# Reworked schedule for the final batch tile: spread-out work of the tile before it, and a chunk-by-chunk pipeline for the pair columns in the tail

A Trainium2 kernel in raw Bass, reviewed for correctness before it was run.

## The reference

~~~python
import numpy as np
import jax
import jax.numpy as jnp
def _softmax(x, axis=-1):
    return jax.nn.softmax(x, axis=axis)
def _gelu(x):
    return jax.nn.gelu(x, approximate=True)
def _silu(x):
    return jax.nn.silu(x)
def _sigmoid(x):
    return jax.nn.sigmoid(x)
def _layernorm(x, axis=-1, eps=1e-05):
    m = jnp.mean(x, axis=axis, keepdims=True)
    v = jnp.var(x, axis=axis, keepdims=True)
    return (x - m) / jnp.sqrt(v + eps)
def _scatter_add(tgt, idx, src, axis=0):
    return tgt.at[idx].add(src)
def _segment_sum(src, seg, n):
    return jax.ops.segment_sum(src, seg, n)
kernel_name = 'mk_dlrm_tower_d1_rec_r8_3b22b2'
def setup_inputs(seed: int=0):
    np.random.seed(seed)
    _w = jnp.asarray
    def _rec_inputs():
        import jax
        import jax.numpy as jnp
        _tk = jax.random.key(seed)
        dense_ctx = jax.random.normal(jax.random.fold_in(_tk, 190), (2048, 16), jnp.float32)
        ids = jnp.stack([jax.random.randint(jax.random.fold_in(_tk, 200 + f), (2048,), 0, v, jnp.int32) for f, v in enumerate([1000, 12500, 1250, 125000, 12500, 1000, 1000, 12500, 1250, 12500, 1250, 12500, 12500, 12500, 1250, 1000, 12500, 12500, 1000, 1000, 1000, 1000, 1000, 1000, 1000, 1000, 1000])], axis=1)
        tbl_0 = 0.05 * jax.random.normal(jax.random.fold_in(_tk, 500 + 0), (1000, 128), jnp.float32)
        tbl_1 = 0.05 * jax.random.normal(jax.random.fold_in(_tk, 500 + 1), (12500, 128), jnp.float32)
        tbl_2 = 0.05 * jax.random.normal(jax.random.fold_in(_tk, 500 + 2), (1250, 128), jnp.float32)
        tbl_3 = 0.05 * jax.random.normal(jax.random.fold_in(_tk, 500 + 3), (125000, 128), jnp.float32)
        tbl_4 = 0.05 * jax.random.normal(jax.random.fold_in(_tk, 500 + 4), (12500, 128), jnp.float32)
        tbl_5 = 0.05 * jax.random.normal(jax.random.fold_in(_tk, 500 + 5), (1000, 128), jnp.float32)
        tbl_6 = 0.05 * jax.random.normal(jax.random.fold_in(_tk, 500 + 6), (1000, 128), jnp.float32)
        tbl_7 = 0.05 * jax.random.normal(jax.random.fold_in(_tk, 500 + 7), (12500, 128), jnp.float32)
        tbl_8 = 0.05 * jax.random.normal(jax.random.fold_in(_tk, 500 + 8), (1250, 128), jnp.float32)
        tbl_9 = 0.05 * jax.random.normal(jax.random.fold_in(_tk, 500 + 9), (12500, 128), jnp.float32)
        tbl_10 = 0.05 * jax.random.normal(jax.random.fold_in(_tk, 500 + 10), (1250, 128), jnp.float32)
        tbl_11 = 0.05 * jax.random.normal(jax.random.fold_in(_tk, 500 + 11), (12500, 128), jnp.float32)
        tbl_12 = 0.05 * jax.random.normal(jax.random.fold_in(_tk, 500 + 12), (12500, 128), jnp.float32)
        tbl_13 = 0.05 * jax.random.normal(jax.random.fold_in(_tk, 500 + 13), (12500, 128), jnp.float32)
        tbl_14 = 0.05 * jax.random.normal(jax.random.fold_in(_tk, 500 + 14), (1250, 128), jnp.float32)
        tbl_15 = 0.05 * jax.random.normal(jax.random.fold_in(_tk, 500 + 15), (1000, 128), jnp.float32)
        tbl_16 = 0.05 * jax.random.normal(jax.random.fold_in(_tk, 500 + 16), (12500, 128), jnp.float32)
        tbl_17 = 0.05 * jax.random.normal(jax.random.fold_in(_tk, 500 + 17), (12500, 128), jnp.float32)
        tbl_18 = 0.05 * jax.random.normal(jax.random.fold_in(_tk, 500 + 18), (1000, 128), jnp.float32)
        tbl_19 = 0.05 * jax.random.normal(jax.random.fold_in(_tk, 500 + 19), (1000, 128), jnp.float32)
        tbl_20 = 0.05 * jax.random.normal(jax.random.fold_in(_tk, 500 + 20), (1000, 128), jnp.float32)
        tbl_21 = 0.05 * jax.random.normal(jax.random.fold_in(_tk, 500 + 21), (1000, 128), jnp.float32)
        tbl_22 = 0.05 * jax.random.normal(jax.random.fold_in(_tk, 500 + 22), (1000, 128), jnp.float32)
        tbl_23 = 0.05 * jax.random.normal(jax.random.fold_in(_tk, 500 + 23), (1000, 128), jnp.float32)
        tbl_24 = 0.05 * jax.random.normal(jax.random.fold_in(_tk, 500 + 24), (1000, 128), jnp.float32)
        tbl_25 = 0.05 * jax.random.normal(jax.random.fold_in(_tk, 500 + 25), (1000, 128), jnp.float32)
        tbl_26 = 0.05 * jax.random.normal(jax.random.fold_in(_tk, 500 + 26), (1000, 128), jnp.float32)
        _rk = jax.random.fold_in(_tk, 7)
        W_top1 = 0.0161733 * jax.random.normal(jax.random.fold_in(_tk, 801), (3823, 512), jnp.float32)
        W_top2 = 0.0441942 * jax.random.normal(jax.random.fold_in(_tk, 802), (512, 256), jnp.float32)
        W_top3 = 0.0625 * jax.random.normal(jax.random.fold_in(_tk, 803), (256, 1), jnp.float32)
        b_top1 = jnp.zeros((512,), jnp.float32)
        b_top2 = jnp.zeros((256,), jnp.float32)
        return (dense_ctx, ids, tbl_0, tbl_1, tbl_2, tbl_3, tbl_4, tbl_5, tbl_6, tbl_7, tbl_8, tbl_9, tbl_10, tbl_11, tbl_12, tbl_13, tbl_14, tbl_15, tbl_16, tbl_17, tbl_18, tbl_19, tbl_20, tbl_21, tbl_22, tbl_23, tbl_24, tbl_25, tbl_26, W_top1, b_top1, W_top2, b_top2, W_top3)
    dense_ctx, ids, tbl_0, tbl_1, tbl_2, tbl_3, tbl_4, tbl_5, tbl_6, tbl_7, tbl_8, tbl_9, tbl_10, tbl_11, tbl_12, tbl_13, tbl_14, tbl_15, tbl_16, tbl_17, tbl_18, tbl_19, tbl_20, tbl_21, tbl_22, tbl_23, tbl_24, tbl_25, tbl_26, W_top1, b_top1, W_top2, b_top2, W_top3 = _rec_inputs()
    def _L0_rec_setup():
        import jax, jax.numpy as jnp
        import numpy as np
        NUM_FEATURES = 27
        FEATURE_DIM = 128
        BATCH = 2048
        _TRIU_I, _TRIU_J = np.triu_indices(NUM_FEATURES, k=1)
        key = jax.random.key(seed)
        embeddings = jax.random.normal(key, (BATCH, NUM_FEATURES, FEATURE_DIM), dtype=jnp.float32)
        return {'embeddings': embeddings}
    _L0_rec_all = _L0_rec_setup()
    _L0_rec_in = {k: v for k, v in _L0_rec_all.items() if k in ()}
    del _L0_rec_all
    return {'dense_ctx': dense_ctx, 'ids': ids, 'tbl_0': tbl_0, 'tbl_1': tbl_1, 'tbl_2': tbl_2, 'tbl_3': tbl_3, 'tbl_4': tbl_4, 'tbl_5': tbl_5, 'tbl_6': tbl_6, 'tbl_7': tbl_7, 'tbl_8': tbl_8, 'tbl_9': tbl_9, 'tbl_10': tbl_10, 'tbl_11': tbl_11, 'tbl_12': tbl_12, 'tbl_13': tbl_13, 'tbl_14': tbl_14, 'tbl_15': tbl_15, 'tbl_16': tbl_16, 'tbl_17': tbl_17, 'tbl_18': tbl_18, 'tbl_19': tbl_19, 'tbl_20': tbl_20, 'tbl_21': tbl_21, 'tbl_22': tbl_22, 'tbl_23': tbl_23, 'tbl_24': tbl_24, 'tbl_25': tbl_25, 'tbl_26': tbl_26, 'W_top1': W_top1, 'b_top1': b_top1, 'W_top2': W_top2, 'b_top2': b_top2, 'W_top3': W_top3}
def reference(dense_ctx, ids, tbl_0, tbl_1, tbl_2, tbl_3, tbl_4, tbl_5, tbl_6, tbl_7, tbl_8, tbl_9, tbl_10, tbl_11, tbl_12, tbl_13, tbl_14, tbl_15, tbl_16, tbl_17, tbl_18, tbl_19, tbl_20, tbl_21, tbl_22, tbl_23, tbl_24, tbl_25, tbl_26, W_top1, b_top1, W_top2, b_top2, W_top3):
    import jax
    import jax.numpy as jnp
    def _L0_rec_ref(embeddings):
        import jax, jax.numpy as jnp
        import numpy as np
        NUM_FEATURES = 27
        FEATURE_DIM = 128
        BATCH = 2048
        _TRIU_I, _TRIU_J = np.triu_indices(NUM_FEATURES, k=1)
        B = embeddings.shape[0]
        interactions = jnp.einsum('bfd,bgd->bfg', embeddings, embeddings)
        flat_interactions = interactions[:, _TRIU_I, _TRIU_J]
        flat_embeddings = embeddings.reshape(B, -1)
        return jnp.concatenate([flat_embeddings, flat_interactions], axis=1)
    e = jnp.stack([tbl_0[ids[:, 0]], tbl_1[ids[:, 1]], tbl_2[ids[:, 2]], tbl_3[ids[:, 3]], tbl_4[ids[:, 4]], tbl_5[ids[:, 5]], tbl_6[ids[:, 6]], tbl_7[ids[:, 7]], tbl_8[ids[:, 8]], tbl_9[ids[:, 9]], tbl_10[ids[:, 10]], tbl_11[ids[:, 11]], tbl_12[ids[:, 12]], tbl_13[ids[:, 13]], tbl_14[ids[:, 14]], tbl_15[ids[:, 15]], tbl_16[ids[:, 16]], tbl_17[ids[:, 17]], tbl_18[ids[:, 18]], tbl_19[ids[:, 19]], tbl_20[ids[:, 20]], tbl_21[ids[:, 21]], tbl_22[ids[:, 22]], tbl_23[ids[:, 23]], tbl_24[ids[:, 24]], tbl_25[ids[:, 25]], tbl_26[ids[:, 26]]], axis=1)
    z = _L0_rec_ref(e)
    z = z.reshape(z.shape[0], -1)
    h = jnp.concatenate([z, dense_ctx], axis=1)
    h = jnp.maximum(h @ W_top1 + b_top1, 0.0)
    h = jnp.maximum(h @ W_top2 + b_top2, 0.0)
    y = h @ W_top3
    return y
_drawn_inputs = setup_inputs
def setup_inputs(seed=0):
    import zlib
    import numpy as np
    out = dict(_drawn_inputs(seed))
    spreads = {'b_top1': (0.0, 0.1), 'b_top2': (0.0, 0.1)}
    factors = {}
    for name, (base, spread) in spreads.items():
        noise = np.random.default_rng([zlib.crc32(name.encode()), seed]).standard_normal(out[name].shape)
        drawn = base * np.exp(spread * noise) if base else spread * noise
        out[name] = jnp.asarray(drawn.astype(out[name].dtype))
    for name, factor in factors.items():
        out[name] = (out[name] * factor).astype(out[name].dtype)
    return out
~~~

## The kernel before

This version passed the check below.

~~~python
import concourse.bass as bass
from concourse import mybir
from contextlib import ExitStack
def dlrm_tower_kernel(nc, dense_ctx, ids, tables, w_top1, b_top1, w_top2, b_top2, w_top3, out):
    fp32 = mybir.dt.float32
    fp32r = mybir.dt.float32r
    i32 = mybir.dt.int32
    ALU = mybir.AluOpType
    ACT = mybir.ActivationFunctionType
    P = 128
    BATCH, NF = ids.shape
    D = tables[0].shape[1]
    NCTX = dense_ctx.shape[1]
    K1, H1 = w_top1.shape
    H2 = w_top2.shape[1]
    TILES = BATCH // P
    NPAIR = NF * (NF - 1) // 2
    NCOL = NPAIR + NCTX + 1
    assert D == P and K1 == NF * D + NCOL - 1 and H1 == 512 and BATCH % P == 0
    GF = 4
    GROUPS = [list(range(f, min(f + GF, NF))) for f in range(0, NF, GF)]
    NG = len(GROUPS)
    COL_CHUNKS = [(c, min(P, NCOL - c)) for c in range(0, NCOL, P)]
    NCC = len(COL_CHUNKS)
    FULL = NCOL // P
    REST = NCOL - FULL * P
    K2 = H1 // P
    PER = H1 // H2
    STAGES = 6
    Q = 32
    NJ = P // Q
    GE = NF + 1
    XW = 2 * GE
    QB = 2
    UNITS = Q // QB
    BANKS = 3
    ctx = ExitStack()
    with ctx:
        def sb(name, shape, dt=fp32):
            return ctx.enter_context(nc.sbuf_tensor(name, shape, dt))
        def ps(name, shape):
            return ctx.enter_context(nc.psum_tensor(name, shape, fp32))
        def sem(name):
            return ctx.enter_context(nc.semaphore(name))
        w_hi = sb("w_hi", [P, NF, H1], fp32r)
        w_lo = sb("w_lo", [P, NF, H1], fp32r)
        w_cols = sb("w_cols", [P, NCC, H1])
        w_2 = sb("w_2", [P, K2, H2])
        emb_x = sb("emb_x", [P, 2, P, Q], fp32r)
        emb = sb("emb", [P, NF * D])
        g_buf = sb("g_buf", [P, 2 * Q * XW])
        gram = sb("gram", [P, NF, NF])
        cols = sb("cols", [P, NCOL])
        ctx_rows = sb("ctx_rows", [P, TILES, NCTX])
        cols_t = sb("cols_t", [P, NCC * P])
        h1 = sb("h1", [P, H1])
        h1_t = sb("h1_t", [P, H1])
        h2 = sb("h2", [P, H2])
        b2_rows = sb("b2_rows", [P, H2])
        w3_rows = sb("w3_rows", [P, H2])
        ident = sb("ident", [P, P])
        idx = sb("idx", [P, TILES, NF], i32)
        y = sb("y", [P, TILES])
        g_raw = g_buf[:, 0:Q * XW].rearrange("p (q n) -> p q n", n=XW)
        g_turned = g_buf[:, Q * XW:2 * Q * XW].rearrange("p (n f) -> p n f", f=Q)
        stage = g_buf[:, 0:STAGES * H1].rearrange("p (s n) -> p s n", s=STAGES)
        ps_t = ps("ps_t", [P, 2, GF * P])
        ps_acc = ps("ps_acc", [P, 2, H1])
        ps_gram = ps("ps_gram", [P, BANKS, 512])
        ps_late = ps("ps_late", [P, 512])
        s_ids = sem("s_ids")
        s_ctx = sem("s_ctx")
        s_const = sem("s_const")
        s_w_raw = [sem(f"s_w_raw{s}") for s in range(STAGES)]
        s_w_late = sem("s_w_late")
        s_gather = [sem(f"s_gather{g}") for g in range(NG)]
        s_zero = sem("s_zero")
        s_ident = sem("s_ident")
        s_pads = sem("s_pads")
        s_ones = sem("s_ones")
        s_w_hi = sem("s_w_hi")
        s_w_lo = sem("s_w_lo")
        s_pe_t = sem("s_pe_t")
        s_emb_hi = sem("s_emb_hi")
        s_emb_lo = sem("s_emb_lo")
        s_emb_mm = sem("s_emb_mm")
        s_gram = sem("s_gram")
        s_act_raw = sem("s_act_raw")
        s_dve_raw = sem("s_dve_raw")
        s_turned = sem("s_turned")
        s_sum = sem("s_sum")
        s_cols = sem("s_cols")
        s_cols_t = sem("s_cols_t")
        s_cols_out = sem("s_cols_out")
        s_acc = sem("s_acc")
        s_h1 = sem("s_h1")
        s_h1_t = sem("s_h1_t")
        s_h1_out = sem("s_h1_out")
        s_l2 = sem("s_l2")
        s_h2 = sem("s_h2")
        s_y = sem("s_y")
        s_stored = sem("s_stored")
        def emb_part(part, f):
            return emb_x[:, part, :, f]
        def group_part(part, g):
            return emb_x[:, part, :, GROUPS[g][0]:GROUPS[g][-1] + 1]
        def turned_bank(n, g):
            return ps_t[:, n % 2, 0:GF * P].rearrange("p (b f) -> p b f", f=GF)[:, :, 0:len(GROUPS[g])]
        def gram_weights(q):
            return emb_x[:, 0, NJ * q:NJ * (q + 1), :].rearrange("p j f -> p (j f)")
        def gram_stream(q):
            return emb_x[:, :, NJ * q:NJ * (q + 1), 0:GE].rearrange("p x j f -> p j x f")
        def raw_blocks(t, j, k):
            rows = slice(j * Q, (j + 1) * Q)
            bank = (UNITS * t + k) % BANKS
            source = ps_gram[rows, bank, 0:QB * NJ * XW].rearrange("p (q n) -> p q n", q=QB)
            return g_raw[rows, k * QB:(k + 1) * QB, :], source[:, :, j * XW:(j + 1) * XW]
        block = ctx.enter_context(nc.Block())
        @block.sync
        def _(sp):
            def load_weights(c):
                s = c % STAGES
                if c >= STAGES:
                    sp.wait_ge(s_w_lo, c - STAGES + 1)
                sp.dma_start(stage[:, s, :], w_top1[c * P:(c + 1) * P, :]).then_inc(s_w_raw[s], 16)
            sp.dma_start(idx[:, :, :].rearrange("p t f -> p (t f)"),
                         ids.rearrange("(p t) f -> p (t f)", t=TILES)).then_inc(s_ids, 16)
            for c in range(NF):
                load_weights(c)
            sp.dma_start(w_cols[:, 0:FULL, :], w_top1[NF * D:(NF + FULL) * D, :].rearrange(
                "(c p) n -> p c n", p=P)).then_inc(s_w_late, 16)
            sp.dma_start(w_cols[0:REST - 1, FULL, :], w_top1[(NF + FULL) * D:K1, :]
                         ).then_inc(s_w_late, 16)
            sp.dma_start(w_cols[REST - 1:REST, FULL, :], b_top1.rearrange("(o n) -> o n", o=1)
                         ).then_inc(s_w_late, 16)
            sp.dma_start(w_2[:, :, :], w_top2.rearrange("(k p) n -> p k n", p=P)
                         ).then_inc(s_w_late, 16)
            rows = dense_ctx.rearrange("(q j t) c -> j q (t c)", j=NJ, t=TILES)
            for j in range(NJ):
                sp.dma_start(ctx_rows[j * Q:(j + 1) * Q, :, :].rearrange("p t c -> p (t c)"),
                             rows[j, :, :]).then_inc(s_ctx, 16)
            sp.wait_ge(s_y, TILES)
            sp.dma_start(out.rearrange("(p t) o -> p (t o)", t=TILES),
                         y[:, :]).then_inc(s_stored, 16)
            sp.wait_ge(s_stored, 16)
        @block.gpsimd
        def _(pool):
            pool.memset(ident[:, :], 0.0).then_inc(s_zero, 1)
            pool.wait_ge(s_zero, 1)
            pool.affine_select(out=ident[:, :], in_=ident[:, :], compare_op=ALU.not_equal, fill=1.0,
                               base=0, pattern=[[-1, P]], channel_multiplier=1).then_inc(s_ident, 1)
            pool.wait_ge(s_ids, 16)
            for t in range(TILES):
                for g in range(NG):
                    if t > 0:
                        pool.wait_ge(s_pe_t, NG * (t - 1) + g + 1)
                    for f in GROUPS[g]:
                        pool.indirect_dma_start(
                            out=emb[:, f * D:(f + 1) * D], out_offset=None, in_=tables[f],
                            in_offset=bass.IndirectOffsetOnAxis(ap=idx[:, t, f:f + 1], axis=0)
                        ).then_inc(s_gather[g], 16)
        @block.tensor
        def _(pe):
            def turn_group(t, g):
                n = NG * t + g
                pe.wait_ge(s_gather[g], (t + 1) * 16 * len(GROUPS[g]))
                if n >= 2:
                    pe.wait_ge(s_emb_lo, n - 1)
                for i, f in enumerate(GROUPS[g]):
                    last = pe.transpose(turned_bank(n, g)[:, :, i], emb[:, f * D:(f + 1) * D],
                                        ident[:, :])
                last.then_inc(s_pe_t, 1)
            def multiply(t, f):
                g = f // GF
                if f == 0 and t >= 2:
                    pe.wait_ge(s_h1, t - 1)
                if f == GROUPS[g][0]:
                    pe.wait_ge(s_emb_lo, NG * t + g + 1)
                    if t == 0:
                        pe.wait_ge(s_w_lo, GROUPS[g][-1] + 1)
                acc = ps_acc[:, t % 2, :]
                pe.matmul(acc, emb_part(0, f), w_hi[:, f, :], start=(f == 0), stop=False)
                pe.matmul(acc, emb_part(0, f), w_lo[:, f, :], start=False, stop=False)
                last = pe.matmul(acc, emb_part(1, f), w_hi[:, f, :], start=False, stop=False)
                if f == GROUPS[g][-1]:
                    last.then_inc(s_emb_mm, 1)
            def multiply_group(t, g):
                for f in GROUPS[g]:
                    multiply(t, f)
            def gram_unit(t, k):
                if k == 0:
                    pe.wait_ge(s_emb_lo, NG * t + NG)
                    if t == 0:
                        pe.wait_ge(s_pads, 1)
                n = UNITS * t + k
                if n >= BANKS:
                    m = n - BANKS
                    if m % 2 == 0:
                        pe.wait_ge(s_act_raw, m // 2 + 1)
                    else:
                        pe.wait_ge(s_dve_raw, m // 2 + 1)
                for i in range(QB):
                    q = k * QB + i
                    last = pe.matmul(
                        ps_gram[:, n % BANKS, i * NJ * XW:(i + 1) * NJ * XW],
                        gram_weights(q), gram_stream(q), start=True, stop=True)
                last.then_inc(s_gram, 1)
            def turn_columns(t):
                pe.wait_ge(s_cols, t + 1)
                if t > 0:
                    pe.wait_ge(s_h2, t)
                if t == 0:
                    pe.wait_ge(s_ones, 1)
                for n, (c, k) in enumerate(COL_CHUNKS):
                    turned = ps_late[0:k, n * P:(n + 1) * P].rearrange("p (q j) -> p j q", j=NJ)
                    last = pe.transpose(turned, cols[:, c:c + k], ident[:, :])
                last.then_inc(s_cols_t, 1)
            def multiply_columns(t):
                pe.wait_ge(s_cols_out, t + 1)
                if t == 0:
                    pe.wait_ge(s_w_late, 64)
                for n, (c, k) in enumerate(COL_CHUNKS):
                    last = pe.matmul(ps_acc[:, t % 2, :], cols_t[0:k, n * P:(n + 1) * P],
                                     w_cols[0:k, n, :], start=False, stop=(n == NCC - 1))
                last.then_inc(s_acc, 1)
            def turn_h1(t):
                pe.wait_ge(s_h1, t + 1)
                for k in range(K2):
                    last = pe.transpose(ps_late[:, k * P:(k + 1) * P], h1[:, k * P:(k + 1) * P],
                                        ident[:, :])
                last.then_inc(s_h1_t, 1)
            def layer_2(t):
                pe.wait_ge(s_h1_out, t + 1)
                for k in range(K2):
                    last = pe.matmul(ps_late[:, 0:H2], h1_t[:, k * P:(k + 1) * P], w_2[:, k, :],
                                     start=(k == 0), stop=(k == K2 - 1))
                last.then_inc(s_l2, 1)
            BEFORE_UNIT = [2, 1, 1, 0, 1, 1, 0, 1, 1, 0, 1, 1, 0, 1, 0, 0]
            assert len(BEFORE_UNIT) == UNITS and sum(BEFORE_UNIT) == NF - 4 * GF
            pe.wait_ge(s_ident, 1)
            turn_group(0, 0)
            turn_group(0, 1)
            for t in range(TILES):
                multiply_group(t, 0)
                turn_group(t, 2)
                multiply_group(t, 1)
                turn_group(t, 3)
                multiply_group(t, 2)
                if t > 0:
                    turn_columns(t - 1)
                turn_group(t, 4)
                if t > 0:
                    multiply_columns(t - 1)
                multiply_group(t, 3)
                turn_group(t, 5)
                if t > 0:
                    turn_h1(t - 1)
                turn_group(t, 6)
                f = 4 * GF
                for k in range(UNITS):
                    for _ in range(BEFORE_UNIT[k]):
                        multiply(t, f)
                        f += 1
                    gram_unit(t, k)
                    if t + 1 < TILES and k in (8, 12):
                        turn_group(t + 1, (k - 8) // 4)
                if t > 0:
                    layer_2(t - 1)
            t = TILES - 1
            turn_columns(t)
            multiply_columns(t)
            turn_h1(t)
            layer_2(t)
        @block.scalar
        def _(act):
            def split_weights(c):
                act.wait_ge(s_w_raw[c % STAGES], 16 * (c // STAGES + 1))
                act.activation(w_hi[:, c, :], stage[:, c % STAGES, :],
                               ACT.Copy).then_inc(s_w_hi, 1)
            def split_group(t, g):
                n = NG * t + g
                act.wait_ge(s_pe_t, n + 1)
                if t > 0:
                    act.wait_ge(s_emb_mm, n - NG + 1)
                    act.wait_ge(s_gram, UNITS * t)
                act.activation(group_part(0, g), turned_bank(n, g),
                               ACT.Copy).then_inc(s_emb_hi, 1)
            def take_columns(t):
                act.wait_ge(s_cols_t, t + 1)
                if t > 0:
                    act.wait_ge(s_acc, t)
                act.activation(cols_t[:, 0:FULL * P], ps_late[:, 0:FULL * P], ACT.Copy)
                act.activation(cols_t[0:REST, FULL * P:NCC * P], ps_late[0:REST, FULL * P:NCC * P],
                               ACT.Copy).then_inc(s_cols_out, 1)
            def relu_h1(t):
                act.wait_ge(s_acc, t + 1)
                if t > 0:
                    act.wait_ge(s_h1_t, t)
                act.activation(h1[:, :], ps_acc[:, t % 2, :], ACT.Relu).then_inc(s_h1, 1)
            def take_h1(t):
                act.wait_ge(s_h1_t, t + 1)
                if t > 0:
                    act.wait_ge(s_l2, t)
                act.activation(h1_t[:, :], ps_late[:, :], ACT.Copy).then_inc(s_h1_out, 1)
            def take_blocks(t, k):
                act.wait_ge(s_gram, UNITS * t + k + 1)
                if k == 0:
                    if t == 0:
                        act.wait_ge(s_w_lo, NF)
                    else:
                        act.wait_ge(s_turned, t)
                for j in range(NJ):
                    target, source = raw_blocks(t, j, k)
                    last = act.activation(target, source, ACT.Copy)
                last.then_inc(s_act_raw, 1)
            act.dma_start(b2_rows[:, :], b_top2.partition_broadcast(P)).then_inc(s_const, 16)
            act.dma_start(w3_rows[:, :],
                          w_top3.rearrange("k o -> (k o)").partition_broadcast(P)
                          ).then_inc(s_const, 16)
            for t in range(TILES):
                for g in range(NG):
                    if t == 0:
                        for c in GROUPS[g]:
                            split_weights(c)
                    split_group(t, g)
                    if t > 0 and g == 3:
                        take_columns(t - 1)
                    if t > 0 and g == 4:
                        relu_h1(t - 1)
                    if t > 0 and g == 5:
                        take_h1(t - 1)
                for k in range(0, UNITS, 2):
                    take_blocks(t, k)
            take_columns(TILES - 1)
            relu_h1(TILES - 1)
            take_h1(TILES - 1)
        @block.vector
        def _(dve):
            def split_weights(c):
                dve.wait_ge(s_w_hi, c + 1)
                dve.tensor_tensor(w_lo[:, c, :], stage[:, c % STAGES, :],
                                  w_hi[:, c, :].bitcast(fp32),
                                  ALU.subtract).then_inc(s_w_lo, 1)
            def split_group(t, g):
                n = NG * t + g
                dve.wait_ge(s_emb_hi, n + 1)
                dve.tensor_tensor(group_part(1, g), turned_bank(n, g),
                                  group_part(0, g).bitcast(fp32),
                                  ALU.subtract).then_inc(s_emb_lo, 1)
            def take_blocks(t, k):
                dve.wait_ge(s_gram, UNITS * t + k + 1)
                if t == 0 and k == 1:
                    dve.wait_ge(s_w_lo, NF)
                for j in range(NJ):
                    target, source = raw_blocks(t, j, k)
                    last = dve.tensor_copy(target, source)
                last.then_inc(s_dve_raw, 1)
            def turn_blocks(t):
                dve.wait_ge(s_act_raw, UNITS // 2 * (t + 1))
                dve.wait_ge(s_dve_raw, UNITS // 2 * (t + 1))
                dve.transpose(g_turned.rearrange("p n f -> p (n f)"),
                              g_raw.rearrange("p q n -> p n q")).then_inc(s_turned, 1)
            def add_parts(t):
                dve.wait_ge(s_turned, t + 1)
                dve.tensor_tensor(gram[:, :, :], g_turned[:, 0:NF, 0:NF],
                                  g_turned[:, GE:GE + NF, 0:NF], ALU.add).then_inc(s_sum, 1)
            def pack_pairs(t, f_from, f_to):
                if f_from == 0:
                    dve.wait_ge(s_sum, t + 1)
                    if t == 0:
                        dve.wait_ge(s_ctx, 16 * NJ)
                    else:
                        dve.wait_ge(s_cols_t, t)
                    dve.tensor_copy(cols[:, NPAIR:NPAIR + NCTX], ctx_rows[:, t, :])
                for f in range(f_from, f_to):
                    c = f * (NF - 1) - f * (f - 1) // 2
                    last = dve.tensor_tensor(cols[:, c:c + NF - 1 - f], gram[:, f + 1:NF, f],
                                             g_turned[:, GE + f, f + 1:NF], ALU.add)
                if f_to == NF - 1:
                    last.then_inc(s_cols, 1)
            def layer_3(t):
                if t == 0:
                    dve.wait_ge(s_const, 32)
                dve.wait_ge(s_l2, t + 1)
                dve.tensor_tensor(h2[:, :], ps_late[:, 0:H2], b2_rows[:, :],
                                  ALU.add).then_inc(s_h2, 1)
                dve.wait_ge(s_h2, t + 1)
                dve.scalar_tensor_tensor(out=h2[:, :], in0=h2[:, :], scalar=0.0,
                                         in1=w3_rows[:, :], op0=ALU.max, op1=ALU.mult,
                                         accum_out=y[:, t:t + 1]).then_inc(s_y, 1)
            dve.memset(emb_x[:, :, :, NF:Q].bitcast(fp32), 0.0).then_inc(s_pads, 1)
            dve.memset(cols[:, NCOL - 1:NCOL], 1.0).then_inc(s_ones, 1)
            for t in range(TILES):
                for g in range(NG):
                    if t == 0:
                        for c in GROUPS[g]:
                            split_weights(c)
                    split_group(t, g)
                    if t > 0:
                        if g == 0:
                            turn_blocks(t - 1)
                        if g == 1:
                            add_parts(t - 1)
                            pack_pairs(t - 1, 0, 10)
                        if g == 2:
                            pack_pairs(t - 1, 10, NF - 1)
                            if t > 1:
                                layer_3(t - 2)
                for k in range(1, UNITS, 2):
                    take_blocks(t, k)
            t = TILES - 1
            turn_blocks(t)
            add_parts(t)
            layer_3(t - 1)
            pack_pairs(t, 0, NF - 1)
            layer_3(t)
N_TABLES = 27
_INS = (["dense_ctx", "ids"] + [f"tbl_{i}" for i in range(N_TABLES)]
        + ["W_top1", "b_top1", "W_top2", "b_top2", "W_top3"])
def kernel(**inputs):
    import numpy as np
    import concourse.bacc as bacc
    from concourse.bass_utils import run_bass_kernel_spmd
    nc = bacc.Bacc("TRN2", target_bir_lowering=False, num_devices=1)
    arrays, aps = {}, {}
    for name in _INS:
        a = np.ascontiguousarray(inputs[name])
        arrays[f"in_{name}"] = a
        aps[name] = nc.dram_tensor(f"in_{name}", a.shape, mybir.dt.from_np(a.dtype),
                                   kind="ExternalInput").ap()
    batch = inputs["ids"].shape[0]
    out = nc.dram_tensor("out", (batch, 1), mybir.dt.float32, kind="ExternalOutput").ap()
    dlrm_tower_kernel(nc, aps["dense_ctx"], aps["ids"], [aps[f"tbl_{i}"] for i in range(N_TABLES)],
                      aps["W_top1"], aps["b_top1"], aps["W_top2"], aps["b_top2"], aps["W_top3"], out)
    r = run_bass_kernel_spmd(nc, [arrays], core_ids=[0])
    return r.results[0]["out"]
~~~

## The change

The last of the 16 batch tiles gets its own schedule, because nothing follows it to hide its serial tail. On TensorE its embedding transposes come early, and its top-layer multiplies, together with the remaining stages of tile 14, are spread between the gram units. After the gram units, the pair columns are handled as three chunks: VectorE signals when a chunk's columns are packed, TensorE transposes that chunk into its own free gram bank, ScalarE copies it out, and TensorE multiplies it. Trips 0 to 14 keep their previous schedule.

~~~diff
--- before.py
+++ after.py
@@ -23,8 +23,10 @@
     COL_CHUNKS = [(c, min(P, NCOL - c)) for c in range(0, NCOL, P)]
     NCC = len(COL_CHUNKS)
     FULL = NCOL // P
     REST = NCOL - FULL * P
+    CHUNK_ENDS = [max(f for f in range(NF) if f * (NF - 1) - f * (f - 1) // 2 < (n + 1) * P)
+                  for n in range(FULL)]
     K2 = H1 // P
     PER = H1 // H2
     STAGES = 6
     Q = 32
@@ -204,25 +206,41 @@
                     last = pe.matmul(
                         ps_gram[:, n % BANKS, i * NJ * XW:(i + 1) * NJ * XW],
                         gram_weights(q), gram_stream(q), start=True, stop=True)
                 last.then_inc(s_gram, 1)
+            def turn_chunk(n, out):
+                c, k = COL_CHUNKS[n]
+                turned = out[0:k, :].rearrange("p (q j) -> p j q", j=NJ)
+                return pe.transpose(turned, cols[:, c:c + k], ident[:, :])
+            def multiply_chunk(t, n):
+                k = COL_CHUNKS[n][1]
+                return pe.matmul(ps_acc[:, t % 2, :], cols_t[0:k, n * P:(n + 1) * P],
+                                 w_cols[0:k, n, :], start=False, stop=(n == NCC - 1))
             def turn_columns(t):
                 pe.wait_ge(s_cols, t + 1)
                 if t > 0:
                     pe.wait_ge(s_h2, t)
                 if t == 0:
                     pe.wait_ge(s_ones, 1)
-                for n, (c, k) in enumerate(COL_CHUNKS):
-                    turned = ps_late[0:k, n * P:(n + 1) * P].rearrange("p (q j) -> p j q", j=NJ)
-                    last = pe.transpose(turned, cols[:, c:c + k], ident[:, :])
+                for n in range(NCC):
+                    last = turn_chunk(n, ps_late[:, n * P:(n + 1) * P])
                 last.then_inc(s_cols_t, 1)
+            def turn_last_columns(t):
+                pe.wait_ge(s_h2, t)
+                for n in range(NCC):
+                    pe.wait_ge(s_cols, t + 1 + n)
+                    turn_chunk(n, ps_gram[:, n, 0:P]).then_inc(s_cols_t, 1)
             def multiply_columns(t):
                 pe.wait_ge(s_cols_out, t + 1)
                 if t == 0:
                     pe.wait_ge(s_w_late, 64)
-                for n, (c, k) in enumerate(COL_CHUNKS):
-                    last = pe.matmul(ps_acc[:, t % 2, :], cols_t[0:k, n * P:(n + 1) * P],
-                                     w_cols[0:k, n, :], start=False, stop=(n == NCC - 1))
+                for n in range(NCC):
+                    last = multiply_chunk(t, n)
+                last.then_inc(s_acc, 1)
+            def multiply_last_columns(t):
+                for n in range(NCC):
+                    pe.wait_ge(s_cols_out, t + 1 + n)
+                    last = multiply_chunk(t, n)
                 last.then_inc(s_acc, 1)
             def turn_h1(t):
                 pe.wait_ge(s_h1, t + 1)
                 for k in range(K2):
@@ -239,9 +257,9 @@
             assert len(BEFORE_UNIT) == UNITS and sum(BEFORE_UNIT) == NF - 4 * GF
             pe.wait_ge(s_ident, 1)
             turn_group(0, 0)
             turn_group(0, 1)
-            for t in range(TILES):
+            for t in range(TILES - 1):
                 multiply_group(t, 0)
                 turn_group(t, 2)
                 multiply_group(t, 1)
                 turn_group(t, 3)
@@ -261,15 +279,35 @@
                     for _ in range(BEFORE_UNIT[k]):
                         multiply(t, f)
                         f += 1
                     gram_unit(t, k)
-                    if t + 1 < TILES and k in (8, 12):
+                    if k in (8, 12):
                         turn_group(t + 1, (k - 8) // 4)
                 if t > 0:
                     layer_2(t - 1)
             t = TILES - 1
-            turn_columns(t)
-            multiply_columns(t)
+            todo = list(range(NF))
+            def multiply_next(count):
+                for _ in range(count):
+                    multiply(t, todo.pop(0))
+            for g, count in ((2, 4), (3, 2), (4, 2), (5, 1), (6, 1)):
+                turn_group(t, g)
+                multiply_next(count)
+            for k in range(UNITS):
+                if k == 2:
+                    turn_columns(t - 1)
+                if k == 6:
+                    multiply_columns(t - 1)
+                if k == 10:
+                    turn_h1(t - 1)
+                if k == 14:
+                    layer_2(t - 1)
+                if k in (3, 5, 8, 9, 12, 13):
+                    multiply_next(1)
+                gram_unit(t, k)
+            multiply_next(len(todo))
+            turn_last_columns(t)
+            multiply_last_columns(t)
             turn_h1(t)
             layer_2(t)
         @block.scalar
         def _(act):
@@ -291,8 +329,14 @@
                     act.wait_ge(s_acc, t)
                 act.activation(cols_t[:, 0:FULL * P], ps_late[:, 0:FULL * P], ACT.Copy)
                 act.activation(cols_t[0:REST, FULL * P:NCC * P], ps_late[0:REST, FULL * P:NCC * P],
                                ACT.Copy).then_inc(s_cols_out, 1)
+            def take_last_columns(t):
+                act.wait_ge(s_acc, t)
+                for n, (c, k) in enumerate(COL_CHUNKS):
+                    act.wait_ge(s_cols_t, t + 1 + n)
+                    act.activation(cols_t[0:k, n * P:(n + 1) * P], ps_gram[0:k, n, 0:P],
+                                   ACT.Copy).then_inc(s_cols_out, 1)
             def relu_h1(t):
                 act.wait_ge(s_acc, t + 1)
                 if t > 0:
                     act.wait_ge(s_h1_t, t)
@@ -316,9 +360,9 @@
             act.dma_start(b2_rows[:, :], b_top2.partition_broadcast(P)).then_inc(s_const, 16)
             act.dma_start(w3_rows[:, :],
                           w_top3.rearrange("k o -> (k o)").partition_broadcast(P)
                           ).then_inc(s_const, 16)
-            for t in range(TILES):
+            for t in range(TILES - 1):
                 for g in range(NG):
                     if t == 0:
                         for c in GROUPS[g]:
                             split_weights(c)
@@ -330,11 +374,22 @@
                     if t > 0 and g == 5:
                         take_h1(t - 1)
                 for k in range(0, UNITS, 2):
                     take_blocks(t, k)
-            take_columns(TILES - 1)
-            relu_h1(TILES - 1)
-            take_h1(TILES - 1)
+            t = TILES - 1
+            for g in range(NG):
+                split_group(t, g)
+            for k in range(0, UNITS, 2):
+                take_blocks(t, k)
+                if k == 4:
+                    take_columns(t - 1)
+                if k == 8:
+                    relu_h1(t - 1)
+                if k == 12:
+                    take_h1(t - 1)
+            take_last_columns(t)
+            relu_h1(t)
+            take_h1(t)
         @block.vector
         def _(dve):
             def split_weights(c):
                 dve.wait_ge(s_w_hi, c + 1)
@@ -375,10 +430,10 @@
                 for f in range(f_from, f_to):
                     c = f * (NF - 1) - f * (f - 1) // 2
                     last = dve.tensor_tensor(cols[:, c:c + NF - 1 - f], gram[:, f + 1:NF, f],
                                              g_turned[:, GE + f, f + 1:NF], ALU.add)
-                if f_to == NF - 1:
-                    last.then_inc(s_cols, 1)
+                    if f == NF - 2 or t == TILES - 1 and f in CHUNK_ENDS:
+                        last.then_inc(s_cols, 1)
             def layer_3(t):
                 if t == 0:
                     dve.wait_ge(s_const, 32)
                 dve.wait_ge(s_l2, t + 1)
@@ -389,9 +444,9 @@
                                          in1=w3_rows[:, :], op0=ALU.max, op1=ALU.mult,
                                          accum_out=y[:, t:t + 1]).then_inc(s_y, 1)
             dve.memset(emb_x[:, :, :, NF:Q].bitcast(fp32), 0.0).then_inc(s_pads, 1)
             dve.memset(cols[:, NCOL - 1:NCOL], 1.0).then_inc(s_ones, 1)
-            for t in range(TILES):
+            for t in range(TILES - 1):
                 for g in range(NG):
                     if t == 0:
                         for c in GROUPS[g]:
                             split_weights(c)
@@ -408,11 +463,25 @@
                                 layer_3(t - 2)
                 for k in range(1, UNITS, 2):
                     take_blocks(t, k)
             t = TILES - 1
+            split_group(t, 0)
+            split_group(t, 1)
+            turn_blocks(t - 1)
+            split_group(t, 2)
+            layer_3(t - 2)
+            split_group(t, 3)
+            add_parts(t - 1)
+            split_group(t, 4)
+            pack_pairs(t - 1, 0, 10)
+            split_group(t, 5)
+            pack_pairs(t - 1, 10, NF - 1)
+            split_group(t, 6)
+            for k in range(1, UNITS, 2):
+                take_blocks(t, k)
+            layer_3(t - 1)
             turn_blocks(t)
             add_parts(t)
-            layer_3(t - 1)
             pack_pairs(t, 0, NF - 1)
             layer_3(t)
 N_TABLES = 27
 _INS = (["dense_ctx", "ids"] + [f"tbl_{i}" for i in range(N_TABLES)]
~~~

## The check

The check is the build for the chip, then a run in the instruction-level simulator with its race detector on. The run must end, and the outputs must be finite and agree with the reference within bounds. The ways it can end:

A. it passes
B. a data race: two accesses to the same memory (SBUF, PSUM or DRAM) that nothing orders, a PSUM bank conflict among them
C. a semaphore race: a wait that different increments can meet, or an increment or clear that is not ordered with a wait and can change what the wait sees
D. deadlock or hang: instructions wait on each other for ever, whether the build finds the cycle, the simulator stops, or the run times out
E. NaN or inf turns up in an output or on the way
F. wrong values: finite, but they differ from the reference by more than the check allows
G. a read of memory that was never written or still holds another tile's data, or an access out of bounds
H. the build refuses the kernel: no space, an operand or instruction that the hardware rules do not allow, or a check of the builder such as low-precision accumulation
I. the chip stops the program with an error

## The review, before the run

Constants: NF=27, NG=7, TILES=16, UNITS=16, BANKS=3, NCOL=368. The chunks are (0,128), (128,128), (256,112). Below, T=15.

**Chunk boundaries (least trusted place).** Row `f` starts at column `f*26 - f*(f-1)/2`.
- Row 5 starts at 120 and ends at 141; row 6 starts at 141. Row 12 starts at 246 and ends at 260; row 13 starts at 260. So `CHUNK_ENDS` = [5, 12].
- At the first signal, columns 0..140 are written, which covers chunk 0. Later writes start at 141.
- At the second signal, columns up to 259 are written, which covers chunk 1. Later writes start at 260.
- Chunk 2 waits for row 25. The context columns are copied before row 0, and the ones column was set at the start.
- TensorE's reads and VectorE's later writes therefore touch disjoint columns.

**`s_cols`.** The condition parses as `f == 25 or (t == 15 and f in CHUNK_ENDS)`. Tiles 0..14 give one increment each, and the call ending at row 10 gives none. Tile 15 gives values 16, 17, 18. `pe.wait_ge(s_cols, t + 1 + n)` asks for exactly these. All increments come from VectorE in order.

**`s_cols_t`, `s_cols_out`, `s_acc`.** Fifteen increments precede the tail on each. The first two then reach 16, 17, 18 and match `t + 1 + n`. `pack_pairs(15)` needs `s_cols_t` at 15, from `turn_columns(14)`. `s_acc` is 15 after `multiply_columns(14)` and 16 at the end.

**Reuse of `ps_gram`.** Units 253, 254, 255 sit in banks 1, 2, 0, read by VectorE, ScalarE, VectorE. `turn_blocks(15)` waits for 128 on both `s_act_raw` and `s_dve_raw`, and the first tail `s_cols` signal follows it on VectorE. All three banks are free before the first transpose. Each chunk uses its own bank, so ScalarE reading bank n never meets TensorE writing bank n+1.

**`ps_late`.** `turn_columns(14)` waits `s_h2 >= 14`. `turn_h1(14)` follows the `s_cols_out` wait, and `layer_2(14)` the `s_h1_out` wait. `turn_last_columns` does not write this bank, yet it waits `s_h2 >= 15`, which protects `turn_h1(15)` from `layer_3(14)`'s read.

**`ps_acc`.** Tile 15 uses bank 1 after `s_h1 >= 14`; tile 14's columns and relu use bank 0. Interleaving does not mix the accumulation groups.

**`cols_t`, `h1`, `h1_t`.** Overwrites are guarded by `s_acc >= 15`, `s_h1_t >= 15` and `s_l2 >= 15`.

**Deadlock on the last trip.**
- `turn_group(15, g)` needs split g-2. VectorE interposes `turn_blocks(14)`, `layer_3(13)`, `add_parts(14)` and the packing of tile 14. These depend only on tile 14's gram work, `layer_2(13)` and `turn_columns(13)`, all issued earlier.
- TensorE at k=6 needs `take_columns(14)`, which sits behind `take_blocks(15,4)`; unit 4 is already issued.
- At k=10 it needs `relu_h1(14)`, behind unit 8. At k=14 it needs `take_h1(14)`, behind unit 12. Both are issued.
- Bank waits look three units back, and the inserted ScalarE stages that stand before some of those copies wait only for TensorE stages issued earlier.
- `layer_3(14)` needs only `layer_2(14)`, issued at k=14. No cycle.

**Coverage of work.** Multiplies: 4+2+2+1+1 early, 6 among the units, 11 after, making 27 in order. `layer_3` runs for 0..12 in the loop, then 13, 14, 15, so `s_y` reaches 16. Groups 0 and 1 of tile 15 are turned in trip 14.

**VectorE's own dependencies.** `s_dve_raw`, `s_turned`, `s_sum` and `s_h2` are still waited on before each same-engine read.

**Shapes and numerics.** `out[0:k, :]` is a 2-D view with the same `(q j)` permutation as before, and the copy reads exactly what was written. Chunk 2 uses 112 partitions on both sides. The accumulation order is unchanged, and no new memory is allocated.

Chances: A 93%, B 2%, C 1%, D 1%, E 0.5%, F 1%, G 0.5%, H 0.7%, I 0.3%.

Forecast: A

## The result

The version passed the check. It also gave the right result on a Trainium2 chip.

## An earlier try

An earlier version of this change failed with a data race:

~~~text
PsumBankConflict: PSUM bank conflict (core 0): Activation READ(ps_late) and the earlier PE WRITE(ps_late) both use PSUM bank 7, partitions 0-31, and nothing orders them: the earlier instruction is PE instruction #2453 and engine Activation is only synchronized with PE instructions through #2451. Two engines may not access one 2048-byte PSUM bank within the same 32-partition quadrant at the same time, reads included and whether or not their bytes overlap (here partitions 0-111 on PE and 0-127 on Activation): the bank is one single-ported RAM per partition and the hardware does not arbitrate. On trn2 the NEFF runs to completion and NRT reports TRAINIUM_NC_ERROR_TYPE_PSUM_COLLISION (NRT_EXEC_COMPLETED_WITH_ERR, code 1004), a colliding read can return corrupted data and a colliding Activation or DVE write is mostly dropped; measured for every pairing of a PE write, an Activation read or write and a DVE read or write in one block, clean across quadrants and across banks. Order the two with a semaphore wait, or put them on different banks. (neuron-cc's scheduler fences such pairs, in a pass concourse does not run; Tile serializes the accesses to each PSUM bank.)
[cut]
~~~

From that version to this one:

~~~diff
--- before.py
+++ after.py
@@ -207,9 +207,9 @@
                         ps_gram[:, n % BANKS, i * NJ * XW:(i + 1) * NJ * XW],
                         gram_weights(q), gram_stream(q), start=True, stop=True)
                 last.then_inc(s_gram, 1)
-            def turn_chunk(n):
+            def turn_chunk(n, out):
                 c, k = COL_CHUNKS[n]
-                turned = ps_late[0:k, n * P:(n + 1) * P].rearrange("p (q j) -> p j q", j=NJ)
+                turned = out[0:k, :].rearrange("p (q j) -> p j q", j=NJ)
                 return pe.transpose(turned, cols[:, c:c + k], ident[:, :])
             def multiply_chunk(t, n):
                 k = COL_CHUNKS[n][1]
@@ -222,13 +222,13 @@
                 if t == 0:
                     pe.wait_ge(s_ones, 1)
                 for n in range(NCC):
-                    last = turn_chunk(n)
+                    last = turn_chunk(n, ps_late[:, n * P:(n + 1) * P])
                 last.then_inc(s_cols_t, 1)
             def turn_last_columns(t):
                 pe.wait_ge(s_h2, t)
                 for n in range(NCC):
                     pe.wait_ge(s_cols, t + 1 + n)
-                    turn_chunk(n).then_inc(s_cols_t, 1)
+                    turn_chunk(n, ps_gram[:, n, 0:P]).then_inc(s_cols_t, 1)
             def multiply_columns(t):
                 pe.wait_ge(s_cols_out, t + 1)
                 if t == 0:
@@ -334,7 +334,7 @@
                 act.wait_ge(s_acc, t)
                 for n, (c, k) in enumerate(COL_CHUNKS):
                     act.wait_ge(s_cols_t, t + 1 + n)
-                    act.activation(cols_t[0:k, n * P:(n + 1) * P], ps_late[0:k, n * P:(n + 1) * P],
+                    act.activation(cols_t[0:k, n * P:(n + 1) * P], ps_gram[0:k, n, 0:P],
                                    ACT.Copy).then_inc(s_cols_out, 1)
             def relu_h1(t):
                 act.wait_ge(s_acc, t + 1)
~~~

## Why

**The bank under the chunk pipeline.** The earlier try decides this. It already had per-chunk signals, but every chunk went into `ps_late[0:k, n * P:(n + 1) * P]`, which is one bank. The tool reported Activation READ(ps_late) against the earlier PE WRITE(ps_late) in bank 7, with 0-111 partitions on PE, the width of chunk 2 (k = 112). ScalarE's wait for an earlier chunk does not order it with a later chunk's transpose. Disjoint columns of the bank do not help.

This version writes `turn_chunk(n, ps_gram[:, n, 0:P])` and reads `ps_gram[0:k, n, 0:P]`. The second dimension of `ps_gram` is the bank, so chunk n has bank n to itself. `s_cols_t` at 16+n follows the write of bank n, and TensorE never returns to that bank. From the failing version to this one, the diff changes only this placing.

**The gram banks' old users.** Units 253, 254 and 255 use banks 1, 2 and 0. No later gram unit waits for their readers. What orders them is VectorE: `turn_blocks(15)` waits for 128 on `s_act_raw` and on `s_dve_raw`, and the first tail signal on `s_cols` comes after that. Chunk 2's signal sent before those waits would let its transpose meet ScalarE's copy of unit 254 in bank 2 (not run).

**Chunk boundaries.** `CHUNK_ENDS` is [5, 12]. Row 5 fills columns 120 to 140 and row 12 fills 246 to 259, so each signal comes after the chunk's last column (127, then 255). Signalling after row 4, which ends at column 119, would leave columns 120 to 127 to be written while TensorE reads them (not run). Tile 15 raises `s_cols` to 16, 17 and 18, matching `pe.wait_ge(s_cols, t + 1 + n)`.

**Order on the last trip.** On TensorE, `multiply_columns(t - 1)` stands before `gram_unit(t, 6)`. On ScalarE, `take_columns(t - 1)` stands after `take_blocks(t, 4)`, whose unit TensorE has already issued. With `if k == 6` on ScalarE instead, ScalarE would wait in `take_blocks(t, 6)` for unit 6, while TensorE, still before unit 6, waited in `multiply_columns` for `s_cols_out` from the `take_columns` behind it. That is a deadlock (not run). The pairs 8 and 10, and 12 and 14, keep the same distance.

**`ps_late` and `ps_acc`.** `turn_h1(15)` overwrites what `layer_3(14)` reads. `pe.wait_ge(s_h2, t)` covers this, and so does `s_cols` at 16, because `layer_3(t - 1)` stands before `turn_blocks(t)` on VectorE. Tile 14 accumulates in bank 0 of `ps_acc` and tile 15 in bank 1, so interleaving them leaves both groups intact.

**What the evidence does not settle.** The pass shows that the simulated run ended with right values and no race found, not that each wait is needed. No timing is shown, so whether the tail got shorter is open. The message from the failed try is cut and shows one fault.

## On a chip

The version gave the right result on a Trainium2 chip. One correct run does not by itself prove the ordering, because accesses that nothing orders need not have met in it; nor would a clean status, since the Trainium skill's page on the PSUM buffer says a read near the edge of a collision can be wrong without an error being raised. That the tail is free of such a meeting rests on the code's waits and on the race detector's pass.

## The review in hindsight

The forecast was right. The deciding step was "Each chunk uses its own bank, so ScalarE reading bank n never meets TensorE writing bank n+1", which is exactly the point on which the earlier try failed. It was backed by placing units 253 to 255 in their banks and finding the waits that free them. The deadlock check also went by code order, unit by unit.

One statement is right but can be added to. The review says the `s_h2 >= 15` wait "protects `turn_h1(15)` from `layer_3(14)`'s read". It does, but it is not the only guard: the following wait on `s_cols` at 16 already implies that read is over, because VectorE runs `layer_3(t - 1)` before `turn_blocks(t)`. The review named the chunk boundaries as the least trusted place. The earlier failure suggests that the choice of PSUM bank deserved that rank more.

## What to carry to other kernels

When one PSUM hand-over is split into smaller pieces with a signal each, check the bank and quadrant of every piece as well as its columns: a reader of piece n on one engine and a writer of piece n+1 on another, in one bank and quadrant with nothing to order them, are a conflict. If the pieces move into banks borrowed from an earlier phase, find the wait that shows each bank's last reader has finished. When stages are interleaved into another engine's loop, compare their positions on both engines in code order.
